# A change to a kernel

A Trainium2 kernel in Tile. Each change is traced through the code before it is run; then its result is given, and at the end why.

## The inputs

From the reference program:

~~~python
kernel_name = 'mk_gnn_resnorm_d1_gnn_r8_d3ed68'
~~~

The reference program's inputs, by name, type and shape:

~~~text
x: float32 [12500, 256]
src: int32 [212500]
dst: int32 [212500]
L0_gnn_W_gc: float32 [256, 256]
L0_gnn_b_gc: float32 [256]
L0_gnn_W_res: float32 [256, 256]
L0_gnn_b_res: float32 [256]
L0_gnn_Wg: float32 [256, 64]
L0_gnn_bg: float32 [64]
L0_gnn_w1: float32 [64, 256, 512]
L0_gnn_b1: float32 [64, 512]
L0_gnn_w2: float32 [64, 512, 256]
L0_gnn_b2: float32 [64, 256]
L0_gnn_gamma: float32 [256]
L0_gnn_beta: float32 [256]
~~~

## The kernel

This version passes the check below. Parts that the changes do not touch are left out, as marked.

~~~python
import heapq
from contextlib import ExitStack
import concourse.bass as bass
import concourse.tile as tile
from concourse import mybir
from concourse._compat import with_exitstack
F32 = mybir.dt.float32
F16 = mybir.dt.float16
BF16 = mybir.dt.bfloat16
I32 = mybir.dt.int32
U32 = mybir.dt.uint32
AF = mybir.ActivationFunctionType
ALU = mybir.AluOpType
AX = mybir.AxisListType
PSUM = bass.MemoryType.PSUM
DRAM = bass.MemoryType.DRAM
P = 128
N = 12500
D = 256
H = 512
E = 64
CAP = 1024
EPS = 1e-5
M = 212500
# ... lines 25 to 27 left out
EP = 125
EC = M // EP
# ... lines 30 to 34 left out
SW = 78
SEG = -(-EC // SW)
RK = 8
GR = 12
HG = 34
HC = HG * GR
HE = HC * P
L = 1624
NL = -(-(M - HE) // L)
UG = HG + NL
MC = UG * GR
SKIP = L - GR * P
BITS = SKIP.bit_length()
LAST = M - HE - (NL - 1) * L
assert LAST <= GR * P
ROWS = MC - (GR - -(-LAST // P))
PA = 40
# ... lines 52 to 59 stand in the diff
ET = 56
NOWHERE = 2 * NP
# ... lines 62 to 79 stand in the diff
ZR = NP - NA
TOKENS_A = [
    27, 26, 25, 24, 23, 22, 21, 20, 19, 19, 18, 18, 18, 18, 18, 18, 17, 17, 17, 16, 16, 16, 16,
    15, 15, 14, 14, 13, 13, 13, 13, 13, 12, 12, 12, 12, 12, 12, 12, 11, 11, 11, 11, 10, 10, 10,
# ... lines 84 to 93 left out
assert MOST_A <= 4 * P
WIDE = 3
RPE = CAP // P
NSLOT = E * RPE
# ... lines 98 to 104 left out
DL = D + E
# ... lines 106 to 134 left out
):
    nc = tc.nc
    V, S, T, GP = nc.vector, nc.scalar, nc.tensor, nc.gpsimd
    DVE, SP = mybir.EngineType.DVE, mybir.EngineType.SP
# ... lines 139 to 141 left out
    dram = ctx.enter_context(tc.tile_pool(name="dram", bufs=1, space=DRAM))
    const = ctx.enter_context(tc.tile_pool(name="const", bufs=1))
    h_d = dram.tile([N, D], F32, name="h_d")
# ... lines 145 to 165 left out
    tables = route.tile([P, 2, 2, NSLOT], I32)
    snd = route.tile([P, NSLOT], BF16)
    total_a = route.tile([P, E], F32)
    slot_a = route.tile([P, NSLOT], I32)
    pos_a = route.tile([P, 2, TA], I32)
# ... lines 171 to 173 left out
    exp_a = route.tile([1, 2, E], I32)
# ... lines 175 to 181 left out
    acc2 = acc.rearrange("p (h n) -> p h n", h=2)
    xs = acc.rearrange("p (t d) -> p t d", d=D)
    edge_stack = ctx.enter_context(ExitStack())
    edge = edge_stack.enter_context(tc.tile_pool(name="edge", bufs=1))
    wcat = edge.tile([P, 4, DL], F32)
    bias = edge.tile([P, DL], F32)
# ... lines 188 to 196 stand in the diff
    bad_n = edge.tile([1, 1], I32)
    def by_group(v):
        return v.rearrange("p (g r) -> p g r", r=GR)
    def hot(o, v2, n, g, lane_b):
        p = v2.shape[0]
        V.tensor_tensor(
# ... lines 203 to 205 left out
            .to_broadcast([p, g, n // 2, 2]),
            v2[:, :, None, :].to_broadcast([p, g, n // 2, 2]),
            op=ALU.is_equal,
        )
    def rsqrt(pool, o, d, tag=""):
        shape = [d.shape[0], d.shape[1]]
        r = pool.tile(shape, F32, name="rsq_r" + tag)
        S.activation(r, d, AF.Sqrt)
# ... lines 214 to 228 left out
    ps2 = sums.enter_context(tc.tile_pool(name="s_ps2", bufs=2, space=PSUM))
    ps1 = sums.enter_context(tc.tile_pool(name="s_ps1", bufs=1, space=PSUM))
    inner = sums.enter_context(ExitStack())
    one = inner.enter_context(tc.tile_pool(name="s_one", bufs=1))
    hp = inner.enter_context(tc.tile_pool(name="s_hot", bufs=5))
# ... lines 234 to 236 left out
    p_banks = [ps1.tile([P, 4 * P], F32, name=f"p{i}") for i in range(2)]
    yp_a = ps1.tile([P, 2, D], F32, name="yp_a")
    hp_a = banks[1]
    RR, RINGS, OR = 4, 5, 4
    ring_all = one.tile([P, RINGS * RR * D1], F32, name="ring")
    ring = [
# ... lines 243 to 246 left out
    line = line_stack.enter_context(tc.tile_pool(name="line", bufs=1))
    HALF = (L + 2) // 2
    raw = line.tile([P, 2 * L + 2 * HALF], F32, name="lines")
    l_src = flat[:NL, :L]
    l_dst = raw[:NL, :L].bitcast(I32)
    l_buf = raw[:NL, L : 2 * L]
# ... lines 253 to 262 left out
    def scrap_of(n):
        nonlocal scrap_at
        v = src_col[:, scrap_at : scrap_at + n]
        scrap_at += n
        assert scrap_at <= MC
        return v
    def scrap_f(n):
        nonlocal scrap_r_at
        v = rel[:, scrap_r_at : scrap_r_at + n]
        scrap_r_at += n
        assert scrap_r_at <= MC
        return v
    dst_t = raw[:EP, :EC].bitcast(I32)
    dst_pc = dst.rearrange("(p c) -> p c", c=EC)
    nc.sync.dma_start(dst_t[:112], dst_pc[:112])
    S.dma_start(dst_t[112:], dst_pc[112:])
# ... lines 279 to 281 left out
    )
    blocks = [(a, min(P, HC - a)) for a in range(0, HC, P)]
    for k, e in enumerate((src, dst)):
        for i, (a, n) in enumerate(blocks):
# ... lines 286 to 304 stand in the diff
        allow_small_or_imprecise_dtypes=True,
    )
    diff = const.tile([P, P], I32)
    GP.iota(diff, pattern=[[1, P]], base=0, channel_multiplier=-1)
    place = const.tile([P, SW], F32)
    GP.iota(
        place, pattern=[[1, SW]], base=1, channel_multiplier=0,
        allow_small_or_imprecise_dtypes=True,
    )
    part_i = const.tile([P, 1], I32)
    GP.iota(part_i, pattern=[[1, 1]], base=0, channel_multiplier=1)
    slots = const.tile([P, NSLOT], F16)
    GP.iota(
        slots, pattern=[[1, NSLOT]], base=0, channel_multiplier=0,
# ... lines 319 to 321 left out
    for b in sorted(set(TOKENS_A), reverse=True):
        n = TOKENS_A.count(b)
        GP.iota(
            from_a[:, a : a + n], pattern=[[b * TU, n]], base=sum(TOKENS_A[:a]) * TU,
            channel_multiplier=0, allow_small_or_imprecise_dtypes=True,
        )
        a += n
    for k, sizes in enumerate((TOKENS_A, TOKENS_B)):
# ... lines 330 to 337 stand in the diff
    V.tensor_copy(idents[:, P:], ident)
    ident_b = scrap_of(64).bitcast(BF16)
    V.tensor_scalar(ident_b, diff, 0.0, None, op0=ALU.is_equal)
    ones_f = const.tile([P, P], F32)
    V.memset(ones_f, 1.0)
    lane = const.tile([P, P], F32)
    V.tensor_copy(lane, lane_b)
    before = const.tile([P, P], BF16)
    V.tensor_scalar(before, diff, 0.0, None, op0=ALU.is_gt)
    below = const.tile([P, E], F32)
    V.tensor_scalar(below, diff[:, :E], 0.0, None, op0=ALU.is_lt)
# ... lines 349 to 353 left out
    V.tensor_scalar(inside, part, RAG - 0.5, None, op0=ALU.is_lt)
    back = const.tile([P, 1], F32)
    V.tensor_scalar_mul(back, part, -1.0)
    steps = const.tile([P, P], F32)
    V.tensor_scalar(steps, diff, 1.0, -0.5, op0=ALU.is_equal, op1=ALU.mult)
    V.scalar_tensor_tensor(steps, ident, 0.5, steps, op0=ALU.mult, op1=ALU.add)
    wrap = const.tile([P, P], F32)
# ... lines 361 to 371 stand in the diff
        nc.sync.dma_start(xs[:r, t0 : t0 + n], part_of(x, t0, n))
    first = [(0, 7), (ET - 7, 7)] + [(t, 7) for t in range(7, ET - 7, 7)]
    second = [(t, n) for t, n in GROUPS if t >= ET] + [(NT - 1, 1)]
    for t0, n in first:
# ... lines 376 to 378 left out
    S.activation(root_at, root_at, AF.Sqrt)
    full, last_n = HC // P, HC % P
    for k, to in enumerate((src_col, rel)):
        S.copy(f_cols[:, k, :full], g_cols[:, k, :full])
        S.copy(f_cols[:last_n, k, full], g_cols[:last_n, k, full])
# ... lines 384 to 390 stand in the diff
        channel_multiplier=0, allow_small_or_imprecise_dtypes=True,
    )
    place = place[:, :EC]
    lent_rows = [flat.bitcast(F32)[:, k * D : (k + 1) * D] for k in range(8)]
# ... lines 395 to 397 left out
    lent_rows += [bias[:, :D]]
    assert len(lent_rows) == EX and EX % RR == 0
    def place_of(c):
        if c < EA:
            return xs[:, ET + c], None
        turn_of = EX + RINGS * RR
        k = (c - EA) % turn_of if c < EA + turn_of + EX else c - EA - turn_of
        if k < EX:
            return lent_rows[k], None
        u, k = divmod(k - EX, RR)
        return ring[u % RINGS][:, k], u % RINGS
    def first_row(c):
        GP.indirect_dma_start(
            out=place_of(c)[0][:, :D],
# ... lines 412 to 428 left out
    key = raw[:EP, EC : 2 * EC]
    ends = raw[:EP, 2 * EC : 2 * EC + EC // 2].bitcast(BF16)
    by_seg = ends[:, : (SEG - 1) * SW].rearrange("p (s c) -> p s c", c=SW)
    V.memset(pos[:, :, RK:], 0)
    V.memset(bad, 0.0)
    V.scalar_tensor_tensor(key, dst_t, float(P), place, op0=ALU.mult, op1=ALU.add)
    V.tensor_tensor(ends[:, : EC - 1], dst_t[:, : EC - 1], dst_t[:, 1:], op=ALU.is_lt)
    V.memset(by_seg[:, :, SW - 1 :], 1.0)
    V.memset(ends[:, EC - 1 :], 1.0)
    V.tensor_tensor(key, key, ends, op=ALU.mult)
    for s in range(SEG):
        V.max(top8[:, s * RK : (s + 1) * RK], key[:, s * SW : min((s + 1) * SW, EC)])
# ... lines 441 to 445 left out
    of_lo = [
        raw[:, EC + i * 2 * P : EC + (i + 1) * 2 * P].bitcast(BF16) for i in range(OH)
    ]
    spread_p = [yp_a.rearrange("p a b -> p (a b)"), tab]
# ... lines 450 to 456 stand in the diff
            )
        S.activation(o, b, AF.Square, bias=back)
        S.activation(o, o, AF.Relu, bias=ones_f[:, 0:1], scale=-1.0)
# ... lines 460 to 464 left out
    V.tensor_scalar(
        some_i, top_i, 7, P - 1, op0=ALU.arith_shift_right, op1=ALU.bitwise_and
    )
    V.tensor_copy(lo2, some_i[:, :, None].to_broadcast([EP, NS, 2]))
    V.tensor_single_scalar(some_i, top_i, 14, op=ALU.arith_shift_right)
    V.tensor_copy(hi2, some_i[:, :, None].to_broadcast([EP, NS, 2]))
# ... lines 471 to 473 left out
    V.tensor_tensor(
        len2.rearrange("p (s k) b -> p s k b", k=RK),
        pos[:, :, :RK, None].to_broadcast([EP, SEG, RK, 2]),
        pos[:, :, 1:, None].to_broadcast([EP, SEG, RK, 2]),
        op=ALU.subtract,
# ... lines 479 to 481 left out
    for j in range(RK):
# ... lines 483 to 485 left out
        of_j = slice(j * SEG, (j + 1) * SEG)
        hot(o_hi, hi2[:, of_j], NT, SEG, lane_b)
        by_two = o_hi.rearrange("p k (a b) -> p k a b", b=2)
        V.tensor_tensor(
            by_two, by_two,
            len2[:, of_j, None, :].to_broadcast([EP, SEG, NT // 2, 2]), op=ALU.mult,
        )
        hot(o_lo, lo2[:, of_j], P, SEG, lane_b)
        for i in range(SEG):
            T.matmul(
# ... lines 496 to 518 stand in the diff
        S.activation(a, d, AF.Sqrt)
        V.reciprocal(a, a)
        V.tensor_mul(b, a, a)
# ... lines 522 to 531 left out
    fac = scrap_f(NE)
# ... lines 533 to 559 left out
    def check_order():
        junk = ends[:, : EC - 1]
# ... lines 562 to 565 left out
    def check_runs():
        runs = top8[:, :SEG]
# ... lines 568 to 574 left out
    def check_windows():
        junk = raw[:, 2 * EC + EC // 2 : 2 * EC + EC // 2 + HC]
        for k, (lim_of, op) in enumerate(((0.0, ALU.is_lt), (float(W), ALU.is_ge))):
# ... lines 578 to 616 left out
        for _ in range(2)
# ... lines 618 to 624 left out
    assert spot <= 4 * PW
    def weights_in():
        nc.sync.dma_start(wg_sb, wg.rearrange("(c p) o -> p c o", p=P))
        for k, (w, b) in enumerate(((w_gc, b_gc), (w_res, b_res))):
# ... lines 629 to 632 left out
        nc.sync.dma_start(b_bc[:, 0], b_gc[None, :].to_broadcast([P, D]))
        nc.sync.dma_start(b_bc[:, 1], b_res[None, :].to_broadcast([P, D]))
        nc.sync.dma_start(bg_bc, bg[None, :].to_broadcast([P, E]))
    def spans(a=0):
        return [(b, min(b + L // 4, L)) for b in range(a, L, L // 4)]
    l_w, l_b = l_src, l_buf.bitcast(I32)
    before_ = l_dst.bitcast(F32)
    fit_p = yp_a[:, 0, 0:1]
    def marking():
        ops = []
        def each(f, a=0):
            for s, e in spans(a):
# ... lines 645 to 651 stand in the diff
            V.memset(left[:, L:], 0.0)
        ops.append(first)
        ops.append(lambda: V.tensor_scalar(
            at_w, l_dst, n0_lane[:NL], 255.0, op0=ALU.subtract, op1=ALU.min
        ))
        each(lambda a, b: V.tensor_tensor(
            is_self[:, a:b], l_src[:, a:b], l_dst[:, a:b], op=ALU.is_equal
        ))
        each(lambda a, b: V.tensor_tensor(
            again[:, a:b], l_dst[:, a:b], l_dst[:, a - 1 : b - 1], op=ALU.is_equal
        ), 1)
        each(lambda a, b: V.tensor_tensor(
            again[:, a:b], is_self[:, a:b], again[:, a:b], op=ALU.mult
        ), 1)
        ops.append(lambda: V.scalar_tensor_tensor(
# ... lines 667 to 673 stand in the diff
            ))
        def fitting():
# ... lines 676 to 683 stand in the diff
            )
            V.tensor_scalar(fits[:, 0:1], fits[:, 1:2], -1.0, 1.0, op0=ALU.mult, op1=ALU.add)
            V.tensor_scalar_mul(fits[:, 1:2], fits[:, 1:2], -1.0)
        ops.append(fitting)
        ops.append(lambda: V.memset(is_self, 1.0))
        ops.append(lambda: V.tensor_tensor_scan(
            before_, is_self, left[:, :L], 0.0, op0=ALU.mult, op1=ALU.add
        ))
        ops.append(fit)
        each(lambda a, b: V.scalar_tensor_tensor(
            left[:, a:b], before_[:, a:b], SKIP + 0.5, left[:, a:b],
            op0=ALU.is_lt, op1=ALU.mult,
        ))
        each(lambda a, b: V.scalar_tensor_tensor(
            l_buf[:, a:b], left[:, a + 1 : b + 1], float(MARK), at_w[:, a:b],
            op0=ALU.mult, op1=ALU.add,
        ))
        each(lambda a, b: V.scalar_tensor_tensor(
            l_w[:, a:b], l_w[:, a:b], float(2 * MARK), l_buf[:, a:b],
# ... lines 703 to 714 left out
    def squeeze(bit, a, n, q):
        by = 1 << bit
        lo = max(a, by)
# ... lines 718 to 732 left out
    def lag_at(t):
        return min(LAG if t < CA else LAG_B, max(1, (ROWS - 10 - t) // 12))
    def at_row(c, f):
        heapq.heappush(todo, (c, len(given_at), f))
        given_at.append(c)
    def later(t, f, k=1):
        at_row(t + k * lag_at(t), f)
    queue = {"gp": [], "pp": []}
    def take(name, t, f):
        queue[name].append(f)
        if len(queue[name]) == 1:
            later(t, f)
    def give(name, t, k=0.5):
        queue[name].pop(0)
        if queue[name]:
            later(t, queue[name][0], k)
    def sync(i, on):
        tc.add_manual_dep(
            i.ins, on.ins.name,
            mybir.DependencyInfo(mybir.DependencyClass.Sync, mybir.DependencyReason.DATA),
# ... lines 753 to 758 stand in the diff
        next_turn(t)
    def next_turn(t):
        while to_turn and turning[0] < 2:
            turning[0] += 1
            to_turn.pop(0)(t)
    def free_turn(t):
        turning[0] -= 1
        next_turn(t)
    spare = flat.bitcast(F32)
    o_of, o_last, row_last = {}, {}, {}
    o_sum = edge.tile([P, 16], F32)
    p_of, s_of = {}, {}
    def one_hot(c):
        assert c < laid_to[0]
        u, j = divmod(c, OR)
        if j == 0:
# ... lines 775 to 791 stand in the diff
            i = GP.indirect_dma_start(
                out=h_row[:, :D],
                out_offset=None,
                in_=x if c < NE else h_d,
                in_offset=bass.IndirectOffsetOnAxis(ap=src_col[:, c : c + 1], axis=0),
# ... lines 797 to 836 stand in the diff
        s = s_of["s"][:, g % 2]
        p = p_of.pop(g)
        if g < HG:
            S.copy(s[:, :n], p[:, :n])
            later(t, lambda t: hold(t, lambda t: turn(g, s, t)))
            return
        S.copy(s[:, D:], p[:, D:])
        at_row(t + 1, lambda t: add_own(g, s, p, t))
    def add_own(g, s, p, t):
        V.scalar_tensor_tensor(
            s[:, :D], own_of.pop(g), s[:, D:], p[:, :D], op0=ALU.mult, op1=ALU.add
        )
        later(t, lambda t: hold(t, lambda t: turn(g, s, t)))
    def turn(g, s, t):
        q = ps2.tile([P, 4 * P], F32, name="q")
# ... lines 852 to 877 stand in the diff
            begin_nodes(t)
    def begin_nodes(t):
        ready = NT if added[0] == UG else first_node(added[0]) // P
# ... lines 881 to 904 left out
    made = set()
# ... lines 906 to 942 left out
    def nodes(t0, n, t):
# ... lines 944 to 951 left out
        def scale(t):
# ... lines 953 to 971 left out
        def begin(t):
# ... lines 973 to 1065 left out
        def ranks(t):
            for i in range(n):
# ... lines 1068 to 1071 left out
                junk = of("junk", [P, E])
# ... lines 1073 to 1109 left out
        def entries(i, k, t):
            at = two.tile([P, NSLOT], BF16, name="at", bufs=4)
# ... lines 1112 to 1114 left out
            lo = v["lo"][:r, i, k : k + 1]
# ... lines 1116 to 1134 left out
    at = 0
# ... lines 1136 to 1138 left out
        for _ in range(k):
# ... lines 1140 to 1176 left out
    def order_of(one, total, room, ord_p, exp, over, by_turns=False):
        junk, cnt, pos, perm = one([E, E]), one([E, 1]), one([E, 2]), one([E, E])
# ... lines 1179 to 1184 left out
        V.scalar_tensor_tensor(
            junk, total[:E], cnt, below[:E], op0=ALU.is_equal, op1=ALU.mult,
            accum_out=pos[:, 1:2],
# ... lines 1188 to 1194 left out
        first, to = ord_p[:, 0], [exp[:, k] for k in range(2)]
# ... lines 1196 to 1202 left out
        V.tensor_reduce(over, more, axis=AX.X, op=ALU.add)
        return junk, cnt, perm
    rank_b, to_b = (sorted_[:, k].bitcast(F32) for k in range(2))
    def pass_a(t):
        began_a[0] = True
        GP.iota(
            rank_b, pattern=[[0, E], [P, RPE]], base=0, channel_multiplier=1,
            allow_small_or_imprecise_dtypes=True,
        )
        GP.iota(
            to_b, pattern=[[CAP, E], [P, RPE]], base=2 * ZR, channel_multiplier=1,
# ... lines 1214 to 1226 left out
        junk, cnt, perm = order_of(
# ... lines 1228 to 1269 left out
        def columns(q):
            i, b, m = parts_a[q]
            if i % 4 == 0:
                _, regs["sp", i // 4] = nc.values_load_multi_w_load_instructions(
                    exp_a[0:1, 0, i : i + 4],
                    engines=[SP],
                    min_val=0,
                    max_val=E - 1,
                    skip_runtime_bounds_check_because="exp_a is an order of the experts",
# ... lines 1279 to 1345 left out
        def turn_rows(q, k0, t):
            z = ps2.tile([P, 4 * P], F32, name="q")
            by = z.rearrange("p (c n) -> p c n", c=2)
# ... lines 1349 to 1384 left out
        def hidden_a(q, j, t):
# ... lines 1386 to 1390 left out
            hp = hp_of[q, j] = hp_a[:, at : at + m]
# ... lines 1392 to 1409 left out
        def product_a(q, k, n, t):
# ... lines 1411 to 1419 left out
            ends = second_products(y, h1[:, :, k * P : k * P + n], w2, n)
# ... lines 1421 to 1477 left out
    scratch = tab[:NL].bitcast(I32)
    def squeezing():
        ops = []
        for i in range(BITS):
            for a in range(0, L, 7 * E):
                n = min(7 * E, L - a)
                ops += squeeze(i, a, n, scratch[:, :n])
        for a in range(0, GR * P, 4 * P):
            v = slice(a, a + 4 * P)
            for k, to in enumerate(l_out):
                q = (before_, l_buf)[k][:, v].bitcast(I32)
                ops += [
                    lambda v=v, q=q, k=k: V.tensor_scalar(
                        q, l_w[:, v], 9, (1 << 14) - 1,
                        op0=ALU.arith_shift_right, op1=ALU.bitwise_and,
# ... lines 1493 to 1495 left out
                    lambda v=v, q=q, to=to: S.copy(to[:, v], q),
                ]
        return ops
# ... lines 1499 to 1525 stand in the diff
        )
# ... lines 1527 to 1532 stand in the diff
    def digits(u):
        k0 = u * CK
        n = min(CK, KG - k0) * G
        s = src_t[:, k0 * G : k0 * G + n]
        dig = digs[u % 2][:, :n]
        V.tensor_single_scalar(dig, s, 7, op=ALU.arith_shift_right)
        V.tensor_copy(hi2s[u % 2][:, :n], dig[:, :, None].to_broadcast([EP, n, 2]))
    def digits_b(u):
# ... lines 1541 to 1546 left out
        V.tensor_copy(
            lo2s[u % 2][:, :m], by_g[:, :, :GD, None].to_broadcast([EP, m, GD, 2])
# ... lines 1549 to 1555 left out
    def compare_b(k):
        u, i = divmod(k, CK)
        hot(o_los[k % 2], lo2s[u % 2][:, i], P, GD, lane_p)
        for j in range(GA):
            S.activation(s_los[k % 2][:, j], lane_b[:EP], AF.Sign, bias=nbs[u % 2][:, i, j : j + 1])
# ... lines 1561 to 1575 left out
        T.matmul(deg, steps, s_sb, start=False, stop=True)
    def counted_c():
        V.tensor_scalar_max(d_out, deg, 1.0)
        V.tensor_sub(s_sb, d_out, d_in)
        V.tensor_single_scalar(s_sb, s_sb, 0.0, op=ALU.is_equal)
# ... lines 1581 to 1590 stand in the diff
    def spread(ops, a, b):
        for i, f in enumerate(ops):
            at_row(a + (b - a) * i // len(ops), lambda t, f=f: f())
    def lanes():
        by_row = scrap_of(P // 2).bitcast(BF16)
        V.tensor_copy(by_row, part.to_broadcast([P, P]))
        T.transpose(lane_p, by_row, ident_b)
    BY_DVE = 2
    for i, (t0, n) in enumerate(first):
# ... lines 1600 to 1603 left out
    for i, (t0, n) in enumerate(second):
# ... lines 1605 to 1613 left out
        at_row(max(0, 4 * u - 35), lambda t, u=u: compare_lo(u))
    for i in (0, NPW // 2):
        at_row(22, lambda t, i=i: zero_piece(i))
# ... lines 1617 to 1622 stand in the diff
    at_row(106, lambda t: weights_in())
    at_row(NE, lambda t: lanes())
    COUNT_FROM, COUNT_TO = 108, CA - 26
# ... lines 1626 to 1630 left out
        at_row(c, lambda t, k=k: compare(k))
# ... lines 1632 to 1634 left out
    for i, f in enumerate((counted, counted_b, counted_c, counted_d, counted_e)):
        at_row(COUNT_TO + 12 + 3 * i, lambda t, f=f: f())
    lays = [(j, which) for j in range(0, GR, 4) for which in range(2)]
    lay_from = HC - AHEAD - (3 * len(lays) + 4 + 4 + NL * GR // P + 6)
    spread(marking(), 108, 158)
    spread(squeezing(), 160, lay_from - 2)
    for i, (j, which) in enumerate(lays):
        at_row(lay_from + 3 * i, lambda t, j=j, w=which: hold(t, lambda t: lay(j, w, t)))
# ... lines 1643 to 1645 left out
    for i, f in enumerate((weigh_c, weigh_d, weigh_e)):
        at_row(434 + 4 * i, lambda t, f=f: f())
    def make_at(share):
        at = [(0, CA + 8), (0.24, CA + 96), (0.36, CA + 232), (1, 955)]
        for (a, r), (b, to) in zip(at, at[1:]):
            if share <= b:
                return r + (to - r) * (share - a) / (b - a)
    MARKS = 8
    def lay_marks(c):
        if c >= HC and c % RR == 0:
            S.copy(ring[place_of(c)[1]][:, :, D], mark[:, c - HC : c - HC + RR])
    def go(c0, c1):
        for c in range(c0, c0 + AHEAD):
            if c < NE and c % 4 == 0:
                look(c // 4 + 1)
                found(c // 4)
            one_hot(c)
        if c0 < NE:
            found(c0 // 4 + AHEAD // 4)
        for c in range(c0, c1):
            row(c)
            if c + MARKS < ROWS:
# ... lines 1668 to 1672 left out
        while todo:
            t, _, f = heapq.heappop(todo)
# ... lines 1675 to 1742 left out
    def cleared(pieces):
        for i in pieces:
            _, u = nc.values_load_multi_w_load_instructions(
                unfit_i[0:1, 0:1],
                engines=[SP],
                min_val=0,
                max_val=1,
                skip_runtime_bounds_check_because="unfit_i is a comparison",
# ... lines 1751 to 1754 left out
    with tc.manual_schedule(engines=EVERY):
# ... lines 1756 to 1782 left out
        V.scalar_tensor_tensor(to_b, held, 0.0, to_b, op0=ALU.is_equal, op1=ALU.mult)
        V.scalar_tensor_tensor(to_b, second, float(ZR), to_b, op0=ALU.mult, op1=ALU.add)
# ... lines 1785 to 1787 left out
    with ExitStack() as stack:
        wp = stack.enter_context(tc.tile_pool(name="w", bufs=3, reuse_waits="tile"))
        one = stack.enter_context(tc.tile_pool(name="x_one", bufs=1, reuse_waits="tile"))
        two = stack.enter_context(tc.tile_pool(name="x_two", bufs=2, reuse_waits="tile"))
        ps1 = stack.enter_context(tc.tile_pool(name="x_ps1", bufs=1, space=PSUM))
        ps2 = stack.enter_context(tc.tile_pool(name="x_ps2", bufs=2, space=PSUM))
# ... lines 1794 to 1808 left out
        def gather(at, n, of=xb_d):
# ... lines 1810 to 1831 left out
        def hidden(w1, b1, xT, m):
# ... lines 1833 to 1835 left out
            for j0 in range(0, 4, per):
                if j0 == 2:
                    yield h1
                hp = ps2.tile([P, 4 * P], F32, name="hp", bufs=3)
# ... lines 1840 to 1859 left out
        def products(w2, bb, h1, m):
            w2 = w2.rearrange("p (c d) -> p c d", d=D)
            for k in range(-(-m // P)):
                r = min(P, m - k * P)
                yp = ps2.tile([P, D], F32, name="yp")
                ends = second_products(yp, h1[:, :, k * P : k * P + r], w2, r)
# ... lines 1866 to 1869 left out
        def outputs(w2, bb, at, gate, h1, m, between=None):
# ... lines 1871 to 1889 left out
        def bring(at, i, k, of=oa_d):
# ... lines 1891 to 1917 left out
        def columns_of(i):
            _, regs["dve", i // REGS] = nc.values_load_multi_w_load_instructions(
                exp_b[0:1, 1, i : i + REGS],
                engines=[DVE],
                min_val=0,
                max_val=(E - 1) * RPE,
                skip_runtime_bounds_check_because="exp_b is an order of the experts",
            )
        def weights_of(q):
# ... lines 1927 to 1929 left out
            if i % REGS == 0:
                _, regs["sp", i // REGS] = nc.values_load_multi_w_load_instructions(
                    exp_b[0:1, 0, i : i + REGS],
                    engines=[SP],
                    min_val=0,
                    max_val=E - 1,
                    skip_runtime_bounds_check_because="exp_b is an order of the experts",
# ... lines 1937 to 2007 left out
        def next_gather():
            if gathers:
                gathers.pop(0)()
            else:
                GP.memset(one.tile([1, 1], F32, name="between"), 0.0)
        for _ in range(AT_ONCE):
# ... lines 2014 to 2025 left out
        begun, last = 0, None
        for q in range(len(parts) + 1):
# ... lines 2028 to 2054 left out
            if more:
                last = outputs(*given_b[i], table(q, 1), gate.pop(q), h1, m, next_gather)
# ... lines 2057 to 2071 left out
                at = two.tile([P, RPE], I32, name="at")
# ... lines 2073 to 2111 left out
    with ExitStack() as stack:
        one = stack.enter_context(tc.tile_pool(name="f_one", bufs=1, reuse_waits="tile"))
# ... lines 2114 to 2117 left out
        ps1 = stack.enter_context(tc.tile_pool(name="f_ps1", bufs=1, space=PSUM))
        ps2 = stack.enter_context(tc.tile_pool(name="f_ps2", bufs=5, space=PSUM))
# ... lines 2120 to 2188 left out
        base = one.tile([P, 2], F32)
# ... lines 2190 to 2196 left out
        for g, units in enumerate(sets):
# ... lines 2198 to 2206 left out
            for u in units:
# ... lines 2208 to 2223 left out
                for i in range(0, n, 2):
# ... lines 2225 to 2240 left out
                    if squared:
                        for j in range(k):
                            V.scalar_tensor_tensor(
                                z[:, i + j], q[:, 2 * j : 2 * j + 2].rearrange("p a b -> p (a b)"),
                                1.0, z[:, i + j], op0=ALU.mult, op1=ALU.add,
                                accum_out=m[:, at + i + j : at + i + j + 1],
# ... lines 2247 to 2253 left out
                if squared:
                    V.tensor_scalar_mul(m[:, of], m[:, of], -1.0 / D)
                    for i in range(n):
                        S.activation(
                            two.tile([P, D], F32, name="junk"), z[:, i], AF.Square,
                            bias=m[:, at + i : at + i + 1],
# ... lines 2260 to 2337 left out
~~~

## The check

Each version is built for the chip and then run in the instruction-level simulator with its race detector on. The run must end, and the outputs must be finite and agree with the reference within bounds. A version can fail by a data race, a semaphore race, a deadlock, NaN or inf, wrong values, a read of memory that it has not written, or a refusal by the build. The simulator fills memory that was never written with NaN and refuses most reads of bytes that still belong to an earlier tile. Tile gives a tile its slot at its first write; tiles of one tag take their slots in the order in which the code first writes them, while other ready work may be reordered; a deadlock over slots is found when the kernel is built.

## Change 1, to the kernel above

~~~diff
--- before.py
+++ after.py
@@ -52,8 +52,19 @@
 CA = PA * GR
 PW = 14 * P
 NPW = 2 * NP // PW
-W = P
 SL = 64
+WAYS = 4
+SUB = GR // WAYS
+W = P // WAYS
+UW = UG * WAYS
+HW = HG * WAYS
+L_PART = SUB * P + 64 // WAYS
+LAST_ROWS = ROWS - (UG - 1) * GR
+ORDER = [e % WAYS * SUB + e // WAYS for e in range(GR)]
+ORDER_LAST = sorted(range(LAST_ROWS), key=lambda r: (r % SUB, r // SUB))
+def row_of(c):
+    g, e = divmod(c, GR)
+    return (ORDER_LAST if g == UG - 1 else ORDER)[e]
 NE = 104
 EA = 40
 EX = 16
@@ -62,18 +73,19 @@
 BEHIND = (1 << 14) - 1
 MARK = 256
 SHIFT = 23
-H_STEP = (GR * P * N << 8) // M
+H_STEP = (SUB * P * N << 8) // M
 L_STEP = (L * N << 8) // M
+K_STEP = (L_PART * N << 8) // M
 L_FROM = HE * N // M
 D1 = D + 1
-def center(g):
+def center(g, k):
     if g < HG:
-        return (H_STEP * g) >> 8
-    return L_FROM + ((L_STEP * (g - HG)) >> 8)
-def first_node(g):
-    return min(max(center(g) - SL, 0), N - W)
-def last_node(g):
-    return min(center(g) + SL, N - W)
+        return (H_STEP * (g * WAYS + k)) >> 8
+    return L_FROM + ((L_STEP * (g - HG) + K_STEP * k) >> 8)
+def first_node(g, k=0):
+    return min(max(center(g, k) - SL, 0), N - W)
+def last_node(g, k):
+    return min(center(g, k) + SL, N - W)
 TU = 16
 TA = 52
 NA = TA * P
@@ -188,9 +200,9 @@
     src_col = edge.tile([P, MC], I32)
     rel = edge.tile([P, MC], F32)
     mark = edge.tile([P, NL * GR], BF16)
-    n0_row = edge.tile([1, UG], I32)
-    n0_b = edge.tile([P, UG], F32)
-    bad = edge.tile([P, 10], F32)
+    n0_row = edge.tile([1, UW], I32)
+    n0_b = edge.tile([P, UW], F32)
+    bad = edge.tile([P, 12], F32)
     fits = edge.tile([P, 2], F32)
     n0_lane = edge.tile([P, 1], F32)
     unfit_i = edge.tile([1, 1], I32)
@@ -286,19 +298,26 @@
             (S, nc.sync)[k].dma_start(
                 g_cols[:n, k, i], e[a * P : (a + n) * P].rearrange("(p c) -> p c", c=P)
             )
-    scrap = mark.bitcast(I32)
-    begin, cen = scrap[:1, :UG], scrap[:1, UG : 2 * UG]
-    lim = scrap[:1, 2 * UG : 4 * UG].bitcast(F32).rearrange("p (k g) -> p k g", k=2)
+    limits_i = line.tile([1, 2 * UW], I32, name="limits_i")
+    limits_f = line.tile([1, 2 * UW], F32, name="limits_f")
+    begin, cen = limits_i[:, :UW], limits_i[:, UW:]
+    lim = limits_f.rearrange("p (k g) -> p k g", k=2)
     nc.sync.dma_start(
-        begin[:, :HG], dst[:HE].rearrange("(a g r) -> a g r", a=1, r=GR * P)[:, :, 0]
+        begin[:, :HW], dst[:HE].rearrange("(a g r) -> a g r", a=1, r=SUB * P)[:, :, 0]
     )
-    nc.sync.dma_start(
-        begin[:, HG : UG - 1],
-        dst[HE : HE + (NL - 1) * L].rearrange("(a g r) -> a g r", a=1, r=L)[:, :, 0],
-    )
-    nc.sync.dma_start(
-        begin[:, UG - 1 :], dst[M - LAST : M - LAST + 1].rearrange("(a g) -> a g", a=1)
-    )
+    def begin_in():
+        nc.sync.dma_start(
+            begin[:, HW : UW - WAYS].rearrange("p (g k) -> p g k", k=WAYS),
+            dst[HE : HE + (NL - 1) * L].rearrange("(a g r) -> a g r", a=1, r=L)[
+                :, :, : (WAYS - 1) * L_PART + 1 : L_PART
+            ],
+        )
+        for k in range(WAYS):
+            a = min(M - LAST + k * L_PART, M - 1)
+            nc.sync.dma_start(
+                begin[:, UW - WAYS + k : UW - WAYS + k + 1],
+                dst[a : a + 1].rearrange("(a g) -> a g", a=1),
+            )
     lane_b = const.tile([P, P], BF16)
     GP.iota(
         lane_b, pattern=[[1, P]], base=0, channel_multiplier=0,
@@ -330,8 +349,11 @@
         for b in set(sizes):
             a, n = sizes.index(b), sizes.count(b)
             GP.memset(room[:, k, a : a + n], float(b * TU))
-    GP.iota(cen[:, :HG], pattern=[[H_STEP, HG]], base=0, channel_multiplier=0)
-    GP.iota(cen[:, HG:], pattern=[[L_STEP, NL]], base=L_FROM << 8, channel_multiplier=0)
+    GP.iota(cen[:, :HW], pattern=[[H_STEP, HW]], base=0, channel_multiplier=0)
+    GP.iota(
+        cen[:, HW:].rearrange("p (g k) -> p g k", k=WAYS), pattern=[[L_STEP, NL], [K_STEP, WAYS]],
+        base=L_FROM << 8, channel_multiplier=0,
+    )
     idents = const.tile([P, 2 * P], F32)
     ident = idents[:, :P]
     V.tensor_scalar(ident, diff, 0.0, None, op0=ALU.is_equal)
@@ -361,11 +383,10 @@
     V.tensor_scalar(wrap, diff, float(1 - P), 0.5, op0=ALU.is_equal, op1=ALU.mult)
     V.tensor_add(steps, steps, wrap)
     V.memset(total, 0.0)
-    zero = hp.tile([P, OR, W], F32, name="o")
+    zero = line.tile([P, 4 * P], F32, name="zero")
     GP.memset(zero, 0.0)
-    zero = zero.rearrange("p a b -> p (a b)")
-    for a in range(0, PW, OR * W):
-        n = min(OR * W, PW - a)
+    for a in range(0, PW, 4 * P):
+        n = min(4 * P, PW - a)
         nc.sync.dma_start(acc_d[0][:, a : a + n], zero[:, :n])
     def x_in(t0, n):
         r = rows(t0)
@@ -384,7 +405,10 @@
         q = ps2.tile([P, 4 * P], F32, name="q")
         for i, (a, n) in enumerate(blocks):
             T.transpose(q[:, a : a + n], f_cols[:n, k, i], ident[:n, :n])
-        S.copy(to[:, :HC], q[:, :HC])
+        S.copy(
+            to[:, :HC].rearrange("p (g r k) -> p g r k", r=SUB, k=WAYS),
+            q[:, :HC].rearrange("p (g k r) -> p g r k", r=SUB, k=WAYS),
+        )
     place = rel[:EP, MC - (SEG * SW) // 2 :].bitcast(BF16)
     GP.iota(
         place.rearrange("p (s c) -> p s c", c=SW), pattern=[[0, SEG], [1, SW]], base=1,
@@ -450,7 +474,7 @@
     def compare_lo(v):
         b, o = spread_p[v % 2], of_lo[v % OH]
         for j in range(4):
-            c = 4 * v + j
+            c = (4 * v + j) // GR * GR + row_of(4 * v + j)
             T.matmul(
                 b[:, j * P : (j + 1) * P], ident_b[:, c : c + 1].to_broadcast([P, P]), lo_b,
                 start=True, stop=True,
@@ -496,23 +520,41 @@
                 deg0, o_lo[:, i], o_hi[:, i],
                 start=j + i == 0, stop=j == RK - 1 and i == SEG - 1,
             )
-    V.tensor_single_scalar(cen, cen, 8, op=ALU.arith_shift_right)
-    V.tensor_scalar(lim[:, 0], cen, float(-SL), 0.0, op0=ALU.add, op1=ALU.max)
-    V.tensor_scalar_min(lim[:, 0], lim[:, 0], float(N - W))
-    V.tensor_scalar(lim[:, 1], cen, float(SL), float(N - W), op0=ALU.add, op1=ALU.min)
-    V.tensor_tensor(lim[:, 0], begin, lim[:, 0], op=ALU.max)
-    V.tensor_tensor(lim[:, 0], lim[:, 0], lim[:, 1], op=ALU.min)
-    V.tensor_copy(n0_row, lim[:, 0])
+    def limit(v):
+        lo, hi_ = lim[:, 0, v], lim[:, 1, v]
+        V.tensor_single_scalar(cen[:, v], cen[:, v], 8, op=ALU.arith_shift_right)
+        V.tensor_scalar(lo, cen[:, v], float(-SL), 0.0, op0=ALU.add, op1=ALU.max)
+        V.tensor_scalar_min(lo, lo, float(N - W))
+        V.tensor_scalar(hi_, cen[:, v], float(SL), float(N - W), op0=ALU.add, op1=ALU.min)
+        V.tensor_tensor(lo, begin[:, v], lo, op=ALU.max)
+        V.tensor_tensor(lo, lo, hi_, op=ALU.min)
+        V.tensor_copy(n0_row[:, v], lo)
+    def spread_limits(v, t):
+        q = ps2.tile([P, 4 * P], F32, name="q")[:, : v.stop - v.start]
+        T.matmul(q, ones_f[0:1], lim[:, 0, v], start=True, stop=True)
+        at_row(t + 4, lambda t: limits_spread(v, q, t))
+    def limits_spread(v, q, t):
+        V.tensor_copy(n0_b[:, v], q)
+        lines = n0_b[:, v].rearrange("p (g k) -> p g k", k=WAYS)
+        V.tensor_tensor(
+            lines[:, :, 1:], lines[:, :, 1:],
+            lines[:, :, :1].to_broadcast([P, NL, WAYS - 1]), op=ALU.subtract,
+        )
+        free_turn(t)
+    of_rows, of_lines = slice(0, HW), slice(HW, UW)
+    limit(of_rows)
     n0_p = ps2.tile([P, 4 * P], F32, name="q")
-    T.matmul(n0_p[:, :UG], ones_f[0:1], lim[:, 0], start=True, stop=True)
+    T.matmul(n0_p[:, :HW], ones_f[0:1], lim[:, 0, of_rows], start=True, stop=True)
     src_hi = scrap_f(NE).bitcast(I32)
     hi = scrap_f(NE)
     V.tensor_single_scalar(src_hi, src_col[:, :NE], 7, op=ALU.arith_shift_right)
     V.tensor_copy(hi, src_hi)
-    V.tensor_copy(n0_b, n0_p[:, :UG])
+    V.tensor_copy(n0_b[:, :HW], n0_p[:, :HW])
+    by_part = rel[:, :HC].rearrange("p (g r k) -> p g r k", r=SUB, k=WAYS)
     V.tensor_sub(
-        by_group(rel[:, :HC]), by_group(rel[:, :HC]),
-        n0_b[:, :HG, None].to_broadcast([P, HG, GR]),
+        by_part, by_part,
+        n0_b[:, :HW].rearrange("p (g k) -> p g k", k=WAYS)[:, :, None, :]
+        .to_broadcast([P, HG, SUB, WAYS]),
     )
     V.tensor_scalar_max(d_in, deg0, 1.0)
     def weight(o, d, a, b):
@@ -645,7 +687,7 @@
                 ops.append(lambda s=s, e=e: f(s, e))
         def first():
             V.scalar_tensor_tensor(
-                l_buf[:, :NL], n0_b[:NL, HG:UG], 1.0, ident[:NL, :NL],
+                l_buf[:, :NL], n0_b[:NL, HW::WAYS], 1.0, ident[:NL, :NL],
                 op0=ALU.mult, op1=ALU.mult, accum_out=n0_lane[:NL],
             )
             V.memset(left[:, 0:1], 0.0)
@@ -667,7 +709,7 @@
             left[:, 1:L], is_self[:, :-1], 0.5, again[:, 1:],
             op0=ALU.is_lt, op1=ALU.mult, accum_out=n_left[:NL],
         ))
-        for i, (lim_of, op) in enumerate(((0.0, ALU.is_lt), (float(W), ALU.is_ge))):
+        for i, (lim_of, op) in enumerate(((0.0, ALU.is_lt), (float(P), ALU.is_ge))):
             ops.append(lambda i=i, lim_of=lim_of, op=op: V.tensor_scalar(
                 is_self, at_w, lim_of, None, op0=op, op1=ALU.add,
                 accum_out=bad[:NL, 2 + i : 3 + i],
@@ -676,8 +718,8 @@
             V.tensor_single_scalar(
                 bad[: NL - 1, 4:5], n_left[: NL - 1], SKIP - 0.5, op=ALU.is_lt
             )
-            V.tensor_reduce(bad[:, 8:9], bad[:, :8], axis=AX.X, op=ALU.add)
-            T.matmul(fit_p, ones_f, bad[:, 8:9], start=True, stop=True)
+            V.tensor_reduce(bad[:, 10:11], bad[:, :10], axis=AX.X, op=ALU.add)
+            T.matmul(fit_p, ones_f, bad[:, 10:11], start=True, stop=True)
         def fit():
             V.tensor_scalar(
                 fits[:, 1:2], fit_p, float(LAST - L), 0.0, op0=ALU.add, op1=ALU.is_gt
@@ -753,6 +795,10 @@
             reason="one wait for several",
         )
     laid_to = [HC]
+    MARKED = 42 * GR
+    lanes_p = [b[:, 4 * P - W :] for b in p_banks]
+    for v in lanes_p:
+        V.tensor_copy(v, lane[:, :W])
     turning, to_turn = [0], []
     def hold(t, f):
         to_turn.append(f)
@@ -775,17 +821,17 @@
             o_of[u] = hp.tile([P, OR, W], F32, name="o")
         if c < NE:
             o_last[u] = V.tensor_scalar(
-                o_of[u][:, j], lane, rel[:, c : c + 1], fac[:, c : c + 1],
+                o_of[u][:, j], lane[:, :W], rel[:, c : c + 1], fac[:, c : c + 1],
                 op0=ALU.is_equal, op1=ALU.mult,
             )
-        else:
-            o_last[u] = V.tensor_scalar(
-                o_of[u][:, j], lane, rel[:, c : c + 1], None,
-                op0=ALU.is_equal, op1=ALU.add, accum_out=o_sum[:, c % 16 : c % 16 + 1],
+        elif j == 0:
+            n = min(OR, ROWS - c)
+            assert c + n <= laid_to[0]
+            o_last[u] = V.tensor_tensor(
+                o_of[u][:, :n], lanes_p[c // GR % 2][:, None].to_broadcast([P, n, W]),
+                rel[:, c : c + n, None].to_broadcast([P, n, W]), op=ALU.is_equal,
             )
     def row(c):
-        g, j = divmod(c, GR)
-        last = j == GR - 1 or c == ROWS - 1
         u, k = divmod(c, RR)
         h_row, turn_of = place_of(c)
         if c >= EA + EX:
@@ -797,40 +843,46 @@
             )
             if k == 0 and turn_of in row_last:
                 sync(i, row_last.pop(turn_of))
-        n = D
-        if g >= HG:
-            n = D1
+        g, j = divmod(c, GR)
         if j == 0:
             p_of[g] = p_banks[g % 2][:, :D1]
             own(g)
-        v, m = divmod(c, OR)
+        if k == RR - 1 or c == ROWS - 1:
+            for to in range(c - k, c + 1):
+                add_row(g, to)
+            del o_of[u]
+            if k == RR - 1 and turn_of is not None:
+                row_last[turn_of] = row_last.pop("last")
+        if j == GR - 1 or c == ROWS - 1:
+            later(c, lambda t: out_of(g, D1 if g >= HG else D, t), 0.5)
+    assert RR == OR and GR % RR == 0
+    def add_row(g, c):
+        n = D1 if g >= HG else D
+        r = row_of(c)
+        k = r // SUB
+        ends = r % SUB == SUB - 1 or g == UG - 1 and r == LAST_ROWS - 1
+        u, m = divmod(c, OR)
         i = T.matmul(
-            p_of[g][:, :n], o_of[v][:, m], h_row[:, :n], start=j == 0, stop=last
+            p_of[g][k * W : (k + 1) * W, :n], o_of[u][:, m], place_of(c)[0][:, :n],
+            start=r % SUB == 0, stop=ends,
         )
         if m == 0:
-            sync(i, o_last.pop(v))
-        if m == OR - 1:
-            del o_of[v]
-        if k == RR - 1 and turn_of is not None:
-            row_last[turn_of] = i
-        if last:
-            later(c, lambda t: out_of(g, n, t), 0.5)
-    own_of, own_begins = {}, {}
+            sync(i, o_last.pop(u))
+        row_last["last"] = i
+    own_of = {}
     def own(g):
         if g < HG:
             return
-        if (g - HG) % 4 == 0:
-            n = min(4, UG - g)
-            own_begins["from"] = g
-            _, own_begins["n0"] = nc.values_load_multi_w_load_instructions(
-                n0_row[0:1, g : g + n],
-                engines=[SP],
-                min_val=0,
-                max_val=N - W,
-                skip_runtime_bounds_check_because="n0_row is clamped where it is made",
-            )
+        _, n0 = nc.values_load_multi_w_load_instructions(
+            n0_row[0:1, g * WAYS : (g + 1) * WAYS],
+            engines=[SP],
+            min_val=0,
+            max_val=N - W,
+            skip_runtime_bounds_check_because="n0_row is clamped where it is made",
+        )
         own_of[g] = spare[:, g % 3 * D : (g % 3 + 1) * D]
-        nc.sync.dma_start(own_of[g], h_d[bass.ds(own_begins["n0"][g - own_begins["from"]], W)])
+        for k in range(WAYS):
+            nc.sync.dma_start(own_of[g][k * W : (k + 1) * W], h_d[bass.ds(n0[k], W)])
     def out_of(g, n, t):
         if g % 2 == 0:
             s_of["s"] = sp2.tile([P, 2, D1], F32, name="s")
@@ -852,26 +904,25 @@
         for h in range(2):
             T.transpose(q[:, h * P : (h + 1) * P], s[:, h * P : (h + 1) * P], ident)
         later(t, lambda t: to_nodes(g, q, t))
-    begins = {}
     begun, added, started, nodes_go = [0], [0], [-100], [False]
     BETWEEN = 12
     def to_nodes(g, q, t):
-        if g % 4 == 0:
-            n = min(4, UG - g)
-            _, r = nc.values_load_multi_w_load_instructions(
-                n0_row[0:1, g : g + n],
-                engines=[DVE],
-                min_val=0,
-                max_val=N - W,
+        _, r = nc.values_load_multi_w_load_instructions(
+            n0_row[0:1, g * WAYS : (g + 1) * WAYS],
+            engines=[DVE],
+            min_val=0,
+            max_val=N - W,
+            skip_runtime_bounds_check_because="n0_row is clamped where it is made",
+        )
+        for k in range(WAYS if g < UG - 1 else -(-LAST_ROWS // SUB)):
+            n0 = nc.s_assert_within(
+                r[k], first_node(g, k), last_node(g, k),
                 skip_runtime_bounds_check_because="n0_row is clamped where it is made",
             )
-            begins["at"] = g, r
-        n0 = nc.s_assert_within(
-            begins["at"][1][g - begins["at"][0]], first_node(g), last_node(g),
-            skip_runtime_bounds_check_because="n0_row is clamped where it is made",
-        )
-        m = acc2[:, :, bass.ds(n0, W)]
-        V.tensor_add(m, q[:, : 2 * P].rearrange("p (h n) -> p h n", h=2), m)
+            m = acc2[:, :, bass.ds(n0, W)]
+            V.tensor_add(
+                m, q[:, : 2 * P].rearrange("p (h k n) -> p h k n", h=2, k=WAYS)[:, :, k], m
+            )
         free_turn(t)
         added[0] = g + 1
         if nodes_go[0]:
@@ -1499,27 +1550,37 @@
     def lay(j, which, t):
         v = l_out[which]
         q = ps2.tile([P, 4 * P], F32, name="q").rearrange("p (a b) -> p a b", b=P)
-        for i in range(4):
-            T.transpose(
-                q[:, i, :NL], v[:, (j + i) * P : (j + i + 1) * P], ident[:NL, :NL]
-            )
+        for i, r in enumerate(ORDER[j : j + 4]):
+            T.transpose(q[:, i, :NL], v[:, r * P : (r + 1) * P], ident[:NL, :NL])
         at_row(t + 4, lambda t: laid(j, which, q, t))
     def laid(j, which, q, t):
-        to = by_group((src_col, rel)[which][:, HC:])[:, :, j : j + 4].rearrange("p g a -> p a g")
-        if which == 0:
-            S.activation(to, q[:, :, :NL], AF.Copy, scale=fits[:, 0:1])
-            free_turn(t)
-        else:
-            S.activation(
-                to, q[:, :, :NL], AF.Identity, scale=fits[:, 0:1], bias=fits[:, 1:2]
-            )
-            free_turn(t)
-            if j == GR - 4:
-                for i in range(0, NL * GR, 4 * P):
-                    at_row(t + 4 + i // P, lambda t, i=i: marks(i))
+        to = by_group((src_col, rel)[which][:, HC:])
+        ends = [
+            (to[:, : NL - 1, j : j + 4].rearrange("p g a -> p a g"), q[:, :, : NL - 1])
+        ]
+        runs = []
+        for i, r in enumerate(ORDER[j : j + 4]):
+            if r < LAST_ROWS:
+                e = ORDER_LAST.index(r)
+                if runs and runs[-1][0] + runs[-1][2] == e and runs[-1][1] + runs[-1][2] == i:
+                    runs[-1][2] += 1
+                else:
+                    runs.append([e, i, 1])
+        for e, i, n in runs:
+            ends.append((to[:, NL - 1, e : e + n], q[:, i : i + n, NL - 1]))
+        for a, b in ends:
+            if which == 0:
+                S.activation(a, b, AF.Copy, scale=fits[:, 0:1])
+            else:
+                S.activation(a, b, AF.Identity, scale=fits[:, 0:1], bias=fits[:, 1:2])
+        free_turn(t)
+        if which and j == GR - 4:
+            for i in range(0, NL * GR, MARKED):
+                at_row(t + 4 + i // P, lambda t, i=i: marks(i))
+            at_row(t + 8 + NL * GR // P, lambda t: check_lines())
     def marks(i):
         c = HC + i
-        n = min(4 * P, MC - c)
+        n = min(MARKED, ROWS - c)
         laid_to[0] = c + n
         V.tensor_single_scalar(
             mark[:, i : i + n], rel[:, c : c + n], MARK - 0.5, op=ALU.is_gt
@@ -1527,6 +1588,33 @@
         V.scalar_tensor_tensor(
             rel[:, c : c + n], mark[:, i : i + n], float(-MARK), rel[:, c : c + n],
             op0=ALU.mult, op1=ALU.add,
+        )
+        g0, g1 = i // GR, min((i + n) // GR, NL - 1)
+        by = n0_b[:, HW:].rearrange("p (g k) -> p g k", k=WAYS)
+        v = rel[:, HC + g0 * GR : HC + g1 * GR].rearrange(
+            "p (g r k) -> p g r k", r=SUB, k=WAYS
+        )[:, :, :, 1:]
+        V.tensor_tensor(
+            v, v, by[:, g0:g1, None, 1:].to_broadcast([P, g1 - g0, SUB, WAYS - 1]),
+            op=ALU.subtract,
+        )
+        if c + n == ROWS:
+            for e, r in enumerate(ORDER_LAST):
+                if r >= SUB:
+                    e += (UG - 1) * GR
+                    V.tensor_scalar(
+                        rel[:, e : e + 1], rel[:, e : e + 1], by[:, NL - 1, r // SUB :][:, :1],
+                        None, op0=ALU.subtract,
+                    )
+    def check_lines():
+        v = rel[:, HC:ROWS]
+        junk = raw[:, : ROWS - HC]
+        V.tensor_scalar(
+            junk, v, 0.0, None, op0=ALU.is_lt, op1=ALU.add, accum_out=bad[:, 8:9]
+        )
+        V.tensor_single_scalar(junk, v, float(P), op=ALU.is_lt)
+        V.scalar_tensor_tensor(
+            junk, v, float(W), junk, op0=ALU.is_ge, op1=ALU.mult, accum_out=bad[:, 9:10]
         )
     deg, deg_s = (b[:, :NT] for b in banks)
     lane_p = tab[:, 7 * E :].bitcast(BF16)
@@ -1581,10 +1669,10 @@
         V.tensor_scalar(
             s_sb, s_sb, 0.5, None, op0=ALU.is_lt, op1=ALU.add, accum_out=bad[:, 5:6]
         )
-        V.tensor_reduce(bad[:, 8:9], bad[:, :8], axis=AX.X, op=ALU.add)
+        V.tensor_reduce(bad[:, 10:11], bad[:, :10], axis=AX.X, op=ALU.add)
     bad_p = banks[1][:1, 2 * P : 2 * P + 1]
     def counted_d():
-        T.matmul(bad_p, ones_f[:, 0:1], bad[:, 8:9], start=True, stop=True)
+        T.matmul(bad_p, ones_f[:, 0:1], bad[:, 10:11], start=True, stop=True)
     def counted_e():
         V.tensor_scalar_add(bad_n, bad_p, float(LAST - L))
         V.tensor_scalar(unfit_i, bad_p, float(LAST - L), 0.0, op0=ALU.add, op1=ALU.is_gt)
@@ -1617,6 +1705,9 @@
     for i, f in enumerate((check_runs, check_order, check_windows)):
         at_row(60 + 10 * i, lambda t, f=f: f())
     at_row(EA + 2 * EX + RINGS * RR + 1, lambda t: lines_in())
+    at_row(46, lambda t: begin_in())
+    at_row(84, lambda t: limit(of_lines))
+    at_row(88, lambda t: hold(t, lambda t: spread_limits(of_lines, t)))
     at_row(98, lambda t: src_in())
     for i in (1, NPW // 2 + 1, 2, NPW // 2 + 2):
         at_row(104, lambda t, i=i: zero_piece(i))
~~~

### Trace

1. Diff, in order.
   - Constants: W goes from 128 to 32, with WAYS=4, SUB=3, L_PART=400, new ORDER lists and per-part centers.
   - Tiles: n0_row, n0_b and bad grow. limits_i, limits_f and zero go into pool `line`; the old `scrap` alias of `mark` goes away.
   - Column copies and compare_lo are permuted.
   - Limits are split into rows and lines, the latter at rows 46, 84 and 88.
   - One-hots become 32 wide and read a lane copy in p_banks. Matmuls go to 32-partition slices and are issued four rows at a time.
   - own and to_nodes use four windows per group.
   - lay/laid skip the absent rows of the last line, marks stops at ROWS, and check_lines is added. The sum of bad moves to column 10.

2. Numbers. HE=34·12·128=52224, so M-HE=160276 and NL=99. UG=133, MC=1596, SKIP=88. LAST=160276-98·1624=1124, which is 9 rows. ROWS=1593 and LAST_ROWS=1593-1584=9. ORDER is 0,3,6,9,1,4,7,10,2,5,8,11; ORDER_LAST is 0,3,6,1,4,7,2,5,8. UW=532, HW=136.

3. Limits. `begin_in` slices offsets 0,400,800,1200 of each of 98 lines into [1,98,4], which is HW..UW-4. The final four come from single elements clamped to M-1. `cen` is written for both ranges by iota, and its largest value, about 12500·256=3.2M, is exact in fp32. The clamp in `limit` is the one in `first_node(g,k)`/`last_node(g,k)`, so the `s_assert_within` bounds hold. The spread matmul has 396 columns, inside one 512-column bank. `marking` at 108 reads `n0_b[:NL, HW::WAYS]`; limits_spread is due about row 92 and subtracts only from parts 1 to 3, so the line base survives.

4. Do 32-node windows hold? A part of 384 edges at 17 per node spans about 23 nodes. For lines about 24 self edges are dropped per part, so part 3 begins near 1224 while its window begins at 1200; (432)/17 is about 25. Exceptional parts are counted by check_windows and check_lines into bad. Padding at 255 minus an offset near 48 stays above P, so `v < P` excludes it from the count.

5. PSUM accumulation. Does `start=r % SUB == 0` clear another part's bits? The output is `p_of[g][k * W : (k + 1) * W, :n]`, one quadrant per part. The Trainium skill's PSUM page clears one bank on the written quadrants only, so four open groups are independent. Rows 0,3,6,9 start, 1,4,7,10 continue and 2,5,8,11 stop. In the last group rows 2,5,8 stop. Quadrant 3 is then stale from group 130 but finite, and to_nodes adds only `-(-LAST_ROWS // SUB)` = 3 parts.

6. `lanes_p` is columns 480..511 of the banks that matmuls write at 0..256. first_mm clears bits, not data, so the values last. VectorE reads that bank while TensorE may write it; they are views of one p_banks tile, and same-bank accesses by two engines within a tensor are serialized. The tensor_tensor has one PSUM input and one SBUF input, which is legal for VectorE.

7. One-hot slots. Tile u is written from one_hot(4u), and its last reader is issued in row(4u+3), as formerly. At c=1592 n=min(4,1)=1, row() takes range(1592,1593), and m==0 pops o_last. The asserts at 408, 912, 1416 and 1593 fall on multiples of four or on ROWS. Ring reuse stores the last matmul of the chunk in row_last. No cyclic wait appears.

8. lay/laid. For j=0 the last line gets rows 0,3,6 at e=0..2; j=4 gives e=3..5; j=8 gives e=6..8. Hence rel and src_col columns 1593..1595 receive nothing from laid. Gathers and one-hots stop at ROWS, and `v = rel[:, HC:ROWS]` stops there too.

9. marks. Formerly `n = min(4 * P, MC - c)` filled mark up to 1188. Now `n = min(MARKED, ROWS - c)`: i=0 writes 0..503, i=504 writes 504..1007, and i=1008 writes 177 columns, 1008..1184. mark has `NL * GR`=1188 columns, so 1185..1187 are not written here. Subtraction ranges are g 0..42, 42..84, 84..98, then the last line column by column; those are covered.

10. Who reads mark's tail? `lay_marks` is unchanged: `S.copy(ring[place_of(c)[1]][:, :, D], mark[:, c - HC : c - HC + RR])`, for c≥HC with c%4=0. The visible guard is `if c + MARKS < ROWS:`; its body is left out, but MARKS is the lead for this helper. At row 1584, c+8=1592 < 1593. For c=1592 the slice is mark[:, 1184:1188]: one written column and three not written. place_of(1592): 1592-40-36=1516, 1516-16=1500, so u=375, k=0, ring 0, a valid target.

11. Are these bytes written under another name? The old `scrap = mark.bitcast(I32)` was the other printed writer; it is removed, and it reached only 1064 of the bf16 columns on partition 0. No printed line initializes mark's end. The three values land in ring column D for rows 1593..1595, which no matmul consumes, so the output would not be poisoned; but ScalarE reads never-written bytes on every schedule.

12. Remaining places. check_lines runs a few rows after the last lay, before counted_c at 454+12+6=472, so bad columns 8 and 9 are in the final sum. Its junk in raw follows the lays. Pool `line` grows by 4256+4256+2048 bytes while the `o` tag falls by 5·1536; the total cannot be formed.

13. Ranking. Arithmetic, quadrants and slots close. The standing fault is the four-column read of mark at c=1592, with three columns left unwritten by the new ROWS bound. It is certain if the left-out guard body calls lay_marks(c + MARKS). The forecast is a refusal for a read of unwritten memory; the uncertainty is whether a dead NaN copy is noticed.

Verdict before the run: it reads memory that it has not written, or goes out of bounds (chance of passing: 42 in 100).

### Result

The version read memory that it had not written, or went out of bounds.

~~~text
RuntimeError: Attempt to read data for sbuf tensor mark_99 (id: 28) accessed memory that's partially uninitialized
~~~

## Trying a fix

Step 10 found this fault. The tensor `mark_99` is `mark`, 1188 columns wide. With `ROWS` = 1593, `marks` writes columns 0 to 1184, and `lay_marks(1592)` reads 1184 to 1187: "partially uninitialized". The left-out guard body is the likely caller. A repair can shorten that copy to the rows present.

~~~diff
--- before.py
+++ after.py
@@ -1745,5 +1745,6 @@
     def lay_marks(c):
         if c >= HC and c % RR == 0:
-            S.copy(ring[place_of(c)[1]][:, :, D], mark[:, c - HC : c - HC + RR])
+            n = min(RR, ROWS - c)
+            S.copy(ring[place_of(c)[1]][:, :n, D], mark[:, c - HC : c - HC + n])
     def go(c0, c1):
         for c in range(c0, c0 + AHEAD):
~~~

At c=1592 the copy takes one column, mark[:, 1184:1185], which the last `marks` call writes; every earlier copy stays four wide and inside the written columns. The three ring entries skipped belong to rows 1593 to 1595, which no matmul reads. No tile grows. The remaining risk is a second fault behind this one: a wrong window or a race in the four-part path, or an unwritten tail in a left-out line. A pass is the likelier result. Chance of passing: 77 in 100.

The patched version passed the check.

The pass confirms the reader: with `lay_marks` cut to `n = min(RR, ROWS - c)`, nothing unwritten is read, and the one printed hunk was tested alone. It cures the fault and gives nothing up: no added order, no lost overlap, and no printed part of the change undone. The caller under `if c + MARKS < ROWS:` is left out, so the call `lay_marks(1592)` is inferred from the guard and from this pass. The patched version was not run on a chip. No other printed place needs mending to meet the check.

## Why change 1 failed

The rule that decides the case comes from the check: SBUF bytes never written may as a rule not be read by a copy, even where nothing uses the values.

Before the change, `n = min(4 * P, MC - c)` protected the same `lay_marks` line: its calls wrote 512, 512 and 164 columns, which filled all 1188.

On a chip this looks harmless (not run): the three values land in column `D` of ring slots 1 to 3, and `for to in range(c - k, c + 1)` multiplies only slot 0. By the printed code, only the checker objects.

The trace in hindsight. Steps 9 and 10 decided it, and step 11 found no other printed writer. Step 1 is too broad on the one-hots: rows below `NE` read `lane[:, :W]` in SBUF, and only later rows read the copy in `p_banks`; nothing rests on it. Steps 10 and 13 leaned on the left-out body under `if c + MARKS < ROWS:`; the pass of the patched version, whose patch lies in `lay_marks`, supports that reading. The first result settles step 13's doubt whether the checker would notice a dead copy: it does. The pass with the other lines unchanged shows that the windows, the quadrant accumulation and the reads of `lanes_p` meet the check; it does not settle them for a chip. Step 12's space total could not be formed; the build accepted it.

To carry over. When a change shortens a producer's last trip from a padded count to the true count, recount the last trip of every reader that steps in fixed blocks, even one whose surplus values nothing uses.
